# A change to a kernel

A Trainium2 kernel in raw Bass. Each change is traced through the code before it is run; then its result is given, and at the end why.

## The inputs

From the reference program:

~~~python
kernel_name = 'mk_cond_resid_d1_seqx_r4_a0b8fd'
_drawn_inputs = setup_inputs
def setup_inputs(seed: int=0):
    np.random.seed(seed)
    _w = jnp.asarray
    def _rec_inputs():
        import jax
        import jax.numpy as jnp
        _rk = jax.random.key(seed)
        x = -0.000125 + 0.9999 * jax.random.normal(jax.random.fold_in(_rk, 1), (32, 256, 256), jnp.float32)
        _lenS = 256 - jax.random.randint(jax.random.fold_in(_rk, 7), (32,), 0, max(1, 256 // 4) + 1, jnp.int32)
        _lenS2 = 256 - jax.random.randint(jax.random.fold_in(_rk, 8), (32,), 0, max(1, 256 // 4) + 1, jnp.int32)
        cond_1024 = -0.00493535 + 1.00056 * jax.random.normal(jax.random.fold_in(_rk, 11), (32, 256), jnp.float32)
        return (x, cond_1024)
    x, cond_1024 = _rec_inputs()
    def _L0_cond_setup():
        import jax, jax.numpy as jnp
        import numpy as np
        import math
        N, T, D, H = (64, 128, 256, 256)
        key = jax.random.key(seed)
        k1, k2, k3, k4 = jax.random.split(key, 4)
        x = jax.random.normal(k1, (N, T, D), dtype=jnp.float32)
        h0 = jax.random.normal(k2, (N, H), dtype=jnp.float32)
        Wx = jax.random.normal(k3, (D, 4 * H), dtype=jnp.float32) / math.sqrt(D)
        Wh = jax.random.normal(k4, (H, 4 * H), dtype=jnp.float32) / math.sqrt(H)
        b = jnp.zeros((4 * H,), dtype=jnp.float32)
        return {'x': x, 'h0': h0, 'Wx': Wx, 'Wh': Wh, 'b': b}
    _L0_cond_all = _L0_cond_setup()
    _L0_cond_in = {k: v for k, v in _L0_cond_all.items() if k in ('Wx', 'Wh', 'b')}
    del _L0_cond_all
    return {'x': x, 'cond_1024': cond_1024, 'L0_cond_Wx': _L0_cond_in['Wx'], 'L0_cond_Wh': _L0_cond_in['Wh'], 'L0_cond_b': _L0_cond_in['b']}
def setup_inputs(seed=0):
    import zlib
    import numpy as np
    out = dict(_drawn_inputs(seed))
    spreads = {'L0_cond_b': (0.0, 0.1)}
    factors = {'cond_1024': 4.679}
    for name, (base, spread) in spreads.items():
        noise = np.random.default_rng([zlib.crc32(name.encode()), seed]).standard_normal(out[name].shape)
        drawn = base * np.exp(spread * noise) if base else spread * noise
        out[name] = jnp.asarray(drawn.astype(out[name].dtype))
    for name, factor in factors.items():
        out[name] = (out[name] * factor).astype(out[name].dtype)
    return out
~~~

## The kernel

This version passes the check below.

~~~python
from contextlib import ExitStack
import concourse.bass as bass
from concourse import mybir
F32 = mybir.dt.float32
BF16 = mybir.dt.bfloat16
ACT = mybir.ActivationFunctionType
ALU = mybir.AluOpType
P = 128
B, T, D = 32, 256, 256
H = 256
GATES = 4
QUADS = P // B
HS = H // QUADS
BLOCKS = HS // 32
CHUNK = 8
SLOTS = 2
ROUND = CHUNK * SLOTS
TURNS = T // ROUND
DMA = 16 * QUADS
GATE_I, GATE_F, GATE_O, GATE_G = range(GATES)
GROUPS = ((GATE_I, 2), (GATE_G, 1), (GATE_O, 1))
def lstm_residual(nc, x, cond, Wx, Wh, bias, out):
    ctx = ExitStack()
    with ctx:
        def sb(name, shape, dt=F32):
            return ctx.enter_context(nc.sbuf_tensor(name, shape, dt))
        def sem(name):
            return ctx.enter_context(nc.semaphore(name))
        wx_sb = sb("wx_sb", [P, BLOCKS, GATES, H])
        wh_sb = sb("wh_sb", [P, BLOCKS, GATES, H])
        bias_f32 = sb("bias_f32", [P, GATES, HS])
        bias_rest = sb("bias_rest", [P, GATES, HS])
        bias_hi = sb("bias_hi", [P, GATES, HS], BF16)
        bias_mid = sb("bias_mid", [P, GATES, HS], BF16)
        bias_lo = sb("bias_lo", [P, GATES, HS], BF16)
        bias_parts = sb("bias_parts", [P, GATES, HS], BF16)
        spread = sb("spread", [P, P], BF16)
        x_sb = sb("x_sb", [P, SLOTS, CHUNK, HS])
        y_sb = sb("y_sb", [P, SLOTS, CHUNK, HS])
        cond_sb = sb("cond_sb", [P, HS])
        xT = sb("xT", [P, 2, HS])
        hT = sb("hT", [P, HS])
        h = sb("h", [P, 2, HS])
        c = sb("c", [P, HS])
        sig_if = sb("sig_if", [P, 2, HS])
        tanh_g = sb("tanh_g", [P, HS])
        sig_o = sb("sig_o", [P, HS])
        tanh_c = sb("tanh_c", [P, HS])
        fc = sb("fc", [P, HS])
        ig = sb("ig", [P, HS])
        gates = [[ctx.enter_context(nc.psum_tensor(f"gates{g}_{p}", [P, 512], F32))
                  for p in range(2)] for g in range(len(GROUPS))]
        s_wx = sem("wx_loaded")
        s_wh = sem("wh_loaded")
        s_bias = sem("bias_loaded")
        s_cond = sem("cond_loaded")
        s_x = [sem(f"x_loaded{s}") for s in range(SLOTS)]
        s_stored = [sem(f"y_stored{s}") for s in range(SLOTS)]
        s_zero = sem("zeros_written")
        s_split = sem("bias_split_steps")
        s_spread = sem("spread_ready")
        s_parts = sem("bias_parts_ready")
        s_xT = sem("xT_ready")
        s_hT = sem("hT_ready")
        s_if = sem("if_in_psum")
        s_g = sem("g_in_psum")
        s_o = sem("o_in_psum")
        s_sig_if = sem("sig_if_ready")
        s_tanh_g = sem("tanh_g_ready")
        s_sig_o = sem("sig_o_ready")
        s_tanh_c = sem("tanh_c_ready")
        s_fc = sem("fc_ready")
        s_ig = sem("ig_ready")
        s_c = sem("c_ready")
        s_h = sem("h_ready")
        s_y = sem("y_ready")
        block = ctx.enter_context(nc.Block())
        def quad(q):
            return slice(B * q, B * q + B)
        def hid(q):
            return slice(HS * q, HS * q + HS)
        @block.sync
        def _(sp):
            def load_x(t0, slot):
                for q in range(QUADS):
                    sp.dma_start(x_sb[quad(q), slot], x[:, bass.ds(t0, CHUNK), hid(q)]).then_inc(s_x[slot], 16)
            def store_y(t0, slot):
                for q in range(QUADS):
                    sp.dma_start(out[:, bass.ds(t0, CHUNK), hid(q)], y_sb[quad(q), slot]).then_inc(s_stored[slot], 16)
            load_x(0, 0)
            for q in range(QUADS):
                sp.dma_start(cond_sb[quad(q), :], cond[:, hid(q)]).then_inc(s_cond, 16)
            for q in range(QUADS):
                sp.dma_start(wh_sb[quad(q)].rearrange("r k g c -> r k (g c)"),
                             Wh[hid(q), :].rearrange("(k r) n -> r k n", k=BLOCKS)).then_inc(s_wh, 16)
            load_x(CHUNK, 1)
            with sp.Fori(0, TURNS - 1) as turn:
                t0 = turn * ROUND
                for slot in range(SLOTS):
                    sp.wait_ge(s_y, t0 + CHUNK * (slot + 1))
                    store_y(t0 + CHUNK * slot, slot)
                    load_x(t0 + CHUNK * slot + ROUND, slot)
            for slot in range(SLOTS):
                sp.wait_ge(s_y, T - ROUND + CHUNK * (slot + 1))
                store_y(T - ROUND + CHUNK * slot, slot)
            for slot in range(SLOTS):
                sp.wait_ge(s_stored[slot], DMA * (T // ROUND))
        @block.gpsimd
        def _(pool):
            nc.gpsimd.memset(spread[:, :], 1.0).then_inc(s_zero, 1)
            pool.wait_ge(s_zero, 1)
            for part in range(QUADS):
                rows = spread[quad(part), :]
                nc.gpsimd.affine_select(out=rows, in_=rows, compare_op=ALU.is_ge, fill=0.0, base=0,
                                        pattern=[[1, P]], channel_multiplier=-B).then_inc(s_zero, 1)
                pool.wait_ge(s_zero, 2 * part + 2)
                nc.gpsimd.affine_select(out=rows, in_=rows, compare_op=ALU.is_ge, fill=0.0, base=B - 1,
                                        pattern=[[-1, P]], channel_multiplier=B).then_inc(s_zero, 1)
                pool.wait_ge(s_zero, 2 * part + 3)
            nc.gpsimd.memset(h[:, 0, 0:1], 0.0).then_inc(s_spread, 1)
        @block.scalar
        def _(act):
            for q in range(QUADS):
                act.dma_start(wx_sb[quad(q)].rearrange("r k g c -> r k (g c)"),
                              Wx[hid(q), :].rearrange("(k r) n -> r k n", k=BLOCKS)).then_inc(s_wx, 16)
            act.wait_ge(s_split, 1)
            for part in range(3):
                act.dma_start(bias_f32[B * part:B * part + QUADS],
                              bias.rearrange("(g q c) -> q g c", g=GATES, q=QUADS)).then_inc(s_bias, 16)
            def step(t0, s):
                t, p = t0 + s, s % 2
                act.wait_ge(s_if, t + 1)
                nc.scalar.activation(sig_if[:, :, :], gates[0][p][:, 0:2 * HS].rearrange("p (g c) -> p g c", g=2),
                                     ACT.Sigmoid).then_inc(s_sig_if, 1)
                act.wait_ge(s_g, t + 1)
                nc.scalar.activation(tanh_g[:, :], gates[1][p][:, 0:HS], ACT.Tanh).then_inc(s_tanh_g, 1)
                act.wait_ge(s_o, t + 1)
                nc.scalar.activation(sig_o[:, :], gates[2][p][:, 0:HS], ACT.Sigmoid).then_inc(s_sig_o, 1)
                act.wait_ge(s_c, t + 1)
                nc.scalar.activation(tanh_c[:, :], c[:, :], ACT.Tanh).then_inc(s_tanh_c, 1)
            with act.Fori(0, TURNS) as turn:
                t0 = turn * ROUND
                for s in range(ROUND):
                    step(t0, s)
        @block.tensor
        def _(pe):
            def product(s, stationary, weights, first, last_sem):
                for gi, (g0, n) in enumerate(GROUPS):
                    for k in range(BLOCKS):
                        for q in range(QUADS):
                            done = nc.tensor.matmul(gates[gi][s % 2][quad(q), 0:n * HS],
                                                    stationary[:, 32 * k:32 * k + 32],
                                                    weights[:, k, g0:g0 + n, hid(q)],
                                                    start=False, stop=last_sem is not None and k == BLOCKS - 1,
                                                    skip_group_check=True)
                    if last_sem is not None:
                        done.then_inc(last_sem[gi], 1)
            def step(t0, s):
                t = t0 + s
                for gi, (g0, n) in enumerate(GROUPS):
                    nc.tensor.matmul(gates[gi][s % 2][:, 0:n * HS], spread[0:96, :],
                                     bias_parts[0:96, g0:g0 + n, :], start=True, stop=False, skip_group_check=True)
                pe.wait_ge(s_xT, t + 1)
                product(s, xT[:, s % 2, :], wx_sb, True, None)
                pe.wait_ge(s_hT, t + 1)
                product(s, hT, wh_sb, False, (s_if, s_g, s_o))
            pe.wait_ge(s_spread, 1)
            pe.wait_ge(s_parts, 3)
            pe.wait_ge(s_wx, DMA)
            pe.wait_ge(s_wh, DMA)
            with pe.Fori(0, TURNS) as turn:
                t0 = turn * ROUND
                for s in range(ROUND):
                    step(t0, s)
        @block.vector
        def _(dve):
            def transpose_x(t0, s):
                if s % CHUNK == 0:
                    slot = (s % ROUND) // CHUNK
                    dve.wait_ge(s_x[slot], (t0 + s - CHUNK * slot) * (DMA // ROUND) + DMA)
                s %= ROUND
                nc.vector.transpose(xT[:, s % 2, :], x_sb[:, s // CHUNK, s % CHUNK, :]).then_inc(s_xT, 1)
            def residual(t0, s):
                s_in = s % ROUND
                slot = s_in // CHUNK
                nc.vector.tensor_tensor(y_sb[:, slot, s_in % CHUNK, :], x_sb[:, slot, s_in % CHUNK, :],
                                        h[:, s_in % 2, :], ALU.add).then_inc(s_y, 1)
            def step(t0, s, first=False, last=False):
                t = t0 + s
                if not (last and s == ROUND - 1):
                    transpose_x(t0, s + 1)
                dve.wait_ge(s_sig_if, t + 1)
                nc.vector.tensor_tensor(fc[:, :], sig_if[:, 1, :], c[:, :], ALU.mult).then_inc(s_fc, 1)
                dve.wait_ge(s_tanh_g, t + 1)
                nc.vector.tensor_tensor(ig[:, :], sig_if[:, 0, :], tanh_g[:, :], ALU.mult).then_inc(s_ig, 1)
                dve.wait_ge(s_ig, t + 1)
                nc.vector.tensor_tensor(c[:, :], fc[:, :], ig[:, :], ALU.add).then_inc(s_c, 1)
                if not (first and s == 0):
                    prev = (s - 1) % ROUND
                    if prev % CHUNK == 0 and not first:
                        dve.wait_ge(s_stored[prev // CHUNK], t0 * (DMA // ROUND))
                    residual(t0, s - 1)
                dve.wait_ge(s_sig_o, t + 1)
                dve.wait_ge(s_tanh_c, t + 1)
                nc.vector.tensor_tensor(h[:, s % 2, :], sig_o[:, :], tanh_c[:, :], ALU.mult).then_inc(s_h, 1)
                dve.wait_ge(s_h, t + 1)
                nc.vector.transpose(hT[:, :], h[:, s % 2, :]).then_inc(s_hT, 1)
            nc.vector.memset(bias_f32[:, :, :], 0.0).then_inc(s_split, 1)
            nc.vector.memset(c[:, :], 0.0)
            dve.wait_ge(s_bias, 3 * 16)
            nc.vector.tensor_copy(bias_hi[:, :, :], bias_f32[:, :, :]).then_inc(s_split, 1)
            dve.wait_ge(s_split, 2)
            nc.vector.tensor_tensor(bias_rest[:, :, :], bias_f32[:, :, :], bias_hi[:, :, :], ALU.subtract).then_inc(s_split, 1)
            dve.wait_ge(s_split, 3)
            nc.vector.tensor_copy(bias_mid[:, :, :], bias_rest[:, :, :]).then_inc(s_split, 1)
            dve.wait_ge(s_split, 4)
            nc.vector.tensor_tensor(bias_lo[:, :, :], bias_rest[:, :, :], bias_mid[:, :, :], ALU.subtract).then_inc(s_split, 1)
            dve.wait_ge(s_split, 5)
            for part, tile in enumerate((bias_hi, bias_mid, bias_lo)):
                nc.vector.tensor_copy(bias_parts[quad(part)], tile[quad(part)]).then_inc(s_parts, 1)
            transpose_x(0, 0)
            dve.wait_ge(s_cond, DMA)
            nc.vector.transpose(hT[:, :], cond_sb[:, :]).then_inc(s_hT, 1)
            for s in range(ROUND):
                step(0, s, first=True)
            with dve.Fori(1, TURNS - 1) as turn:
                t0 = turn * ROUND
                for s in range(ROUND):
                    step(t0, s)
            for s in range(ROUND):
                step(T - ROUND, s, last=True)
            residual(T - ROUND, ROUND - 1)
_INS = ["x", "cond_1024", "L0_cond_Wx", "L0_cond_Wh", "L0_cond_b"]
def kernel(**inputs):
    import numpy as _np
    import concourse.bacc as _bacc
    from concourse import mybir as _mybir
    from concourse.bass_utils import run_bass_kernel_spmd as _run
    nc = _bacc.Bacc("TRN2", target_bir_lowering=False, num_devices=1)
    arrays, args = {}, []
    for name in _INS:
        a = _np.ascontiguousarray(inputs[name])
        arrays[f"in_{name}"] = a
        args.append(nc.dram_tensor(f"in_{name}", a.shape, _mybir.dt.from_np(a.dtype), kind="ExternalInput").ap())
    shape = arrays["in_x"].shape
    args.append(nc.dram_tensor("out_y", shape, _mybir.dt.from_np(arrays["in_x"].dtype), kind="ExternalOutput").ap())
    lstm_residual(nc, *args)
    r = _run(nc, [arrays], core_ids=[0])
    return r.results[0]["out_y"]
~~~

## The check

Each version is built for the chip and then run in the instruction-level simulator with its race detector on. The run must end, and the outputs must be finite and agree with the reference within bounds. A version can fail by a data race, a semaphore race, a deadlock, NaN or inf, wrong values, a read of memory that it has not written, or a refusal by the build. The simulator fills memory that was never written with NaN and refuses most reads of bytes that still belong to an earlier tile.

## Change 1, to the kernel above

~~~diff
--- before.py
+++ after.py
@@ -2,23 +2,33 @@
 import concourse.bass as bass
 from concourse import mybir
 F32 = mybir.dt.float32
+F16 = mybir.dt.float16
 BF16 = mybir.dt.bfloat16
+I32 = mybir.dt.int32
 ACT = mybir.ActivationFunctionType
 ALU = mybir.AluOpType
+AX_X = mybir.AxisListType.X
 P = 128
 B, T, D = 32, 256, 256
 H = 256
 GATES = 4
 QUADS = P // B
 HS = H // QUADS
-BLOCKS = HS // 32
+BLOCKS = H // P
+HB = BLOCKS * B
 CHUNK = 8
 SLOTS = 2
 ROUND = CHUNK * SLOTS
-TURNS = T // ROUND
+ROUNDS = T // ROUND
+ACT_STEPS = 4 * ROUND
 DMA = 16 * QUADS
 GATE_I, GATE_F, GATE_O, GATE_G = range(GATES)
-GROUPS = ((GATE_I, 2), (GATE_G, 1), (GATE_O, 1))
+ORDER = (GATE_G, GATE_I, GATE_F, GATE_O)
+H_SCALE = 2.0 ** 14
+W_TOP = 2.0 ** 14
+W_LEAST = 2.0 ** -20
+EXPONENT = 0x7F800000
+PARTS = 3
 def lstm_residual(nc, x, cond, Wx, Wh, bias, out):
     ctx = ExitStack()
     with ctx:
@@ -26,59 +36,90 @@
             return ctx.enter_context(nc.sbuf_tensor(name, shape, dt))
         def sem(name):
             return ctx.enter_context(nc.semaphore(name))
-        wx_sb = sb("wx_sb", [P, BLOCKS, GATES, H])
-        wh_sb = sb("wh_sb", [P, BLOCKS, GATES, H])
-        bias_f32 = sb("bias_f32", [P, GATES, HS])
-        bias_rest = sb("bias_rest", [P, GATES, HS])
-        bias_hi = sb("bias_hi", [P, GATES, HS], BF16)
-        bias_mid = sb("bias_mid", [P, GATES, HS], BF16)
-        bias_lo = sb("bias_lo", [P, GATES, HS], BF16)
-        bias_parts = sb("bias_parts", [P, GATES, HS], BF16)
-        spread = sb("spread", [P, P], BF16)
+        wx_raw = sb("wx_raw", [P, BLOCKS, GATES * H])
+        wh_raw = sb("wh_raw", [P, BLOCKS, GATES * H])
+        wx_sb = sb("wx_sb", [P, BLOCKS, BLOCKS, GATES, P])
+        wh_hi = sb("wh_hi", [P, BLOCKS, BLOCKS, GATES, P], F16)
+        wh_lo = sb("wh_lo", [P, BLOCKS, BLOCKS, GATES, P], F16)
+        w_max = sb("w_max", [P, 1])
+        w_all_max = sb("w_all_max", [P, 1])
+        w_clamped = sb("w_clamped", [P, 1])
+        w_pow2 = sb("w_pow2", [P, 1])
+        w_inv = sb("w_inv", [P, 1])
+        w_scale = sb("w_scale", [P, 1])
+        full_scale = sb("full_scale", [P, 1])
+        un_scale = sb("un_scale", [P, 1])
+        bias_raw = sb("bias_raw", [P, GATES * H])
+        bias_scaled = sb("bias_scaled", [P, BLOCKS, GATES, P])
+        bias_rest = sb("bias_rest", [P, BLOCKS, GATES, P])
+        bias_hi = sb("bias_hi", [P, BLOCKS, GATES, P], BF16)
+        bias_mid = sb("bias_mid", [P, BLOCKS, GATES, P], BF16)
+        bias_parts = sb("bias_parts", [P, BLOCKS, GATES, P], BF16)
+        ones = sb("ones", [P, CHUNK * B], BF16)
+        cond_sb = sb("cond_sb", [P, HS])
+        cond_T = sb("cond_T", [P, HB])
+        cond_scaled = sb("cond_scaled", [P, HB])
+        cond_rest = sb("cond_rest", [P, HB])
+        cond_parts = sb("cond_parts", [P, PARTS, HB], BF16)
         x_sb = sb("x_sb", [P, SLOTS, CHUNK, HS])
+        xT = sb("xT", [P, SLOTS, CHUNK, BLOCKS, B])
+        yT = sb("yT", [P, SLOTS, CHUNK, HB])
         y_sb = sb("y_sb", [P, SLOTS, CHUNK, HS])
-        cond_sb = sb("cond_sb", [P, HS])
-        xT = sb("xT", [P, 2, HS])
-        hT = sb("hT", [P, HS])
-        h = sb("h", [P, 2, HS])
-        c = sb("c", [P, HS])
-        sig_if = sb("sig_if", [P, 2, HS])
-        tanh_g = sb("tanh_g", [P, HS])
-        sig_o = sb("sig_o", [P, HS])
-        tanh_c = sb("tanh_c", [P, HS])
-        fc = sb("fc", [P, HS])
-        ig = sb("ig", [P, HS])
-        gates = [[ctx.enter_context(nc.psum_tensor(f"gates{g}_{p}", [P, 512], F32))
-                  for p in range(2)] for g in range(len(GROUPS))]
+        h_hi = sb("h_hi", [P, HB], F16)
+        h_lo = sb("h_lo", [P, HB], F16)
+        h_f32 = sb("h_f32", [P, HB])
+        c = sb("c", [P, HB])
+        tanh_g = sb("tanh_g", [P, HB])
+        sig_i = sb("sig_i", [P, HB])
+        sig_f = sb("sig_f", [P, HB])
+        sig_o = sb("sig_o", [P, HB])
+        tanh_c = sb("tanh_c", [P, HB])
+        ig = sb("ig", [P, HB])
+        fc = sb("fc", [P, HB])
+        gates = [[ctx.enter_context(nc.psum_tensor(f"gate{g}_{s}", [P, BLOCKS, CHUNK, B], F32))
+                  for g in range(GATES)] for s in range(SLOTS)]
         s_wx = sem("wx_loaded")
         s_wh = sem("wh_loaded")
         s_bias = sem("bias_loaded")
         s_cond = sem("cond_loaded")
         s_x = [sem(f"x_loaded{s}") for s in range(SLOTS)]
         s_stored = [sem(f"y_stored{s}") for s in range(SLOTS)]
-        s_zero = sem("zeros_written")
-        s_split = sem("bias_split_steps")
-        s_spread = sem("spread_ready")
-        s_parts = sem("bias_parts_ready")
+        s_wmax = sem("w_max_ready")
+        s_all_max = sem("w_all_max_ready")
+        s_scale = sem("scale_steps")
+        s_wx_scaled = sem("wx_scaled")
+        s_whi = sem("wh_hi_ready")
+        s_wlo = sem("wh_lo_ready")
+        s_zero = sem("bias_rows_zeroed")
+        s_bstep = sem("bias_split_steps")
+        s_bparts = sem("bias_parts_ready")
+        s_cstep = sem("cond_split_steps")
+        s_cparts = sem("cond_parts_ready")
+        s_czero = sem("c_zeroed")
         s_xT = sem("xT_ready")
-        s_hT = sem("hT_ready")
-        s_if = sem("if_in_psum")
-        s_g = sem("g_in_psum")
-        s_o = sem("o_in_psum")
-        s_sig_if = sem("sig_if_ready")
+        s_gate = {g: sem(f"{n}_in_psum") for g, n in zip(ORDER, "gifo")}
         s_tanh_g = sem("tanh_g_ready")
+        s_sig_i = sem("sig_i_ready")
+        s_sig_f = sem("sig_f_ready")
         s_sig_o = sem("sig_o_ready")
         s_tanh_c = sem("tanh_c_ready")
+        s_ig = sem("ig_ready")
         s_fc = sem("fc_ready")
-        s_ig = sem("ig_ready")
         s_c = sem("c_ready")
-        s_h = sem("h_ready")
+        s_hi = sem("h_hi_ready")
+        s_h = sem("h_f32_ready")
+        s_lo = sem("h_lo_ready")
+        s_yT = sem("yT_ready")
         s_y = sem("y_ready")
         block = ctx.enter_context(nc.Block())
         def quad(q):
             return slice(B * q, B * q + B)
         def hid(q):
             return slice(HS * q, HS * q + HS)
+        def by_block(raw, m):
+            return raw.rearrange("p (gq m r) -> p m gq r", m=BLOCKS, r=B)[:, m]
+        def packed(tile):
+            return tile.rearrange("p g (q r) -> p (g q) r", r=B)
         @block.sync
         def _(sp):
             def load_x(t0, slot):
@@ -87,149 +128,241 @@
             def store_y(t0, slot):
                 for q in range(QUADS):
                     sp.dma_start(out[:, bass.ds(t0, CHUNK), hid(q)], y_sb[quad(q), slot]).then_inc(s_stored[slot], 16)
+            for q in range(0, QUADS, 2):
+                sp.dma_start(wh_raw[quad(q)], Wh[hid(q), :].rearrange("(k r) n -> r k n", k=BLOCKS)).then_inc(s_wh, 16)
             load_x(0, 0)
             for q in range(QUADS):
                 sp.dma_start(cond_sb[quad(q), :], cond[:, hid(q)]).then_inc(s_cond, 16)
-            for q in range(QUADS):
-                sp.dma_start(wh_sb[quad(q)].rearrange("r k g c -> r k (g c)"),
-                             Wh[hid(q), :].rearrange("(k r) n -> r k n", k=BLOCKS)).then_inc(s_wh, 16)
+            for q in range(0, QUADS, 2):
+                sp.dma_start(wx_raw[quad(q)], Wx[hid(q), :].rearrange("(k r) n -> r k n", k=BLOCKS)).then_inc(s_wx, 16)
             load_x(CHUNK, 1)
-            with sp.Fori(0, TURNS - 1) as turn:
+            with sp.Fori(0, ROUNDS - 1) as turn:
                 t0 = turn * ROUND
                 for slot in range(SLOTS):
-                    sp.wait_ge(s_y, t0 + CHUNK * (slot + 1))
+                    sp.wait_ge(s_xT, turn * SLOTS + slot + 1)
+                    load_x(t0 + ROUND + CHUNK * slot, slot)
+                    sp.wait_ge(s_y, turn * SLOTS + slot + 1)
                     store_y(t0 + CHUNK * slot, slot)
-                    load_x(t0 + CHUNK * slot + ROUND, slot)
             for slot in range(SLOTS):
-                sp.wait_ge(s_y, T - ROUND + CHUNK * (slot + 1))
+                sp.wait_ge(s_y, (ROUNDS - 1) * SLOTS + slot + 1)
                 store_y(T - ROUND + CHUNK * slot, slot)
             for slot in range(SLOTS):
-                sp.wait_ge(s_stored[slot], DMA * (T // ROUND))
+                sp.wait_ge(s_stored[slot], DMA * ROUNDS)
         @block.gpsimd
         def _(pool):
-            nc.gpsimd.memset(spread[:, :], 1.0).then_inc(s_zero, 1)
-            pool.wait_ge(s_zero, 1)
-            for part in range(QUADS):
-                rows = spread[quad(part), :]
-                nc.gpsimd.affine_select(out=rows, in_=rows, compare_op=ALU.is_ge, fill=0.0, base=0,
-                                        pattern=[[1, P]], channel_multiplier=-B).then_inc(s_zero, 1)
-                pool.wait_ge(s_zero, 2 * part + 2)
-                nc.gpsimd.affine_select(out=rows, in_=rows, compare_op=ALU.is_ge, fill=0.0, base=B - 1,
-                                        pattern=[[-1, P]], channel_multiplier=B).then_inc(s_zero, 1)
-                pool.wait_ge(s_zero, 2 * part + 3)
-            nc.gpsimd.memset(h[:, 0, 0:1], 0.0).then_inc(s_spread, 1)
+            nc.gpsimd.memset(bias_raw[:, :], 0.0).then_inc(s_zero, 1)
+            pool.wait_ge(s_wmax, 1)
+            nc.gpsimd.partition_all_reduce(w_all_max[:, :], w_max[:, :], P, bass.bass_isa.ReduceOp.max).then_inc(s_all_max, 1)
+            nc.gpsimd.memset(ones[:, :], 1.0).then_inc(s_bstep, 1)
+            pool.wait_ge(s_bias, 16 * PARTS)
+            pool.wait_ge(s_scale, 6)
+            for m in range(BLOCKS):
+                nc.gpsimd.tensor_scalar(packed(bias_scaled[:, m]), by_block(bias_raw[:, :], m), full_scale[:, 0:1],
+                                        None, ALU.mult).then_inc(s_bstep, 1)
+            pool.wait_ge(s_bstep, 3)
+            nc.gpsimd.tensor_copy(bias_hi[:], bias_scaled[:]).then_inc(s_bstep, 1)
+            pool.wait_ge(s_bstep, 4)
+            nc.gpsimd.tensor_tensor(bias_rest[:], bias_scaled[:], bias_hi[:], ALU.subtract).then_inc(s_bstep, 1)
+            pool.wait_ge(s_bstep, 5)
+            nc.gpsimd.tensor_copy(bias_mid[:], bias_rest[:]).then_inc(s_bstep, 1)
+            pool.wait_ge(s_bstep, 6)
+            nc.gpsimd.tensor_tensor(bias_parts[:], bias_rest[:], bias_mid[:], ALU.subtract).then_inc(s_bstep, 1)
+            pool.wait_ge(s_bstep, 7)
+            nc.gpsimd.tensor_copy(bias_parts[quad(0)], bias_hi[quad(0)]).then_inc(s_bparts, 1)
+            nc.gpsimd.tensor_copy(bias_parts[quad(1)], bias_mid[quad(1)]).then_inc(s_bparts, 1)
         @block.scalar
         def _(act):
-            for q in range(QUADS):
-                act.dma_start(wx_sb[quad(q)].rearrange("r k g c -> r k (g c)"),
-                              Wx[hid(q), :].rearrange("(k r) n -> r k n", k=BLOCKS)).then_inc(s_wx, 16)
-            act.wait_ge(s_split, 1)
-            for part in range(3):
-                act.dma_start(bias_f32[B * part:B * part + QUADS],
-                              bias.rearrange("(g q c) -> q g c", g=GATES, q=QUADS)).then_inc(s_bias, 16)
+            for q in range(1, QUADS, 2):
+                act.dma_start(wh_raw[quad(q)], Wh[hid(q), :].rearrange("(k r) n -> r k n", k=BLOCKS)).then_inc(s_wh, 16)
+            for q in range(1, QUADS, 2):
+                act.dma_start(wx_raw[quad(q)], Wx[hid(q), :].rearrange("(k r) n -> r k n", k=BLOCKS)).then_inc(s_wx, 16)
+            act.wait_ge(s_zero, 1)
+            for part in range(PARTS):
+                act.dma_start(bias_raw[B * part:B * part + 1, :], bias.rearrange("(a n) -> a n", a=1)).then_inc(s_bias, 16)
+            act.wait_ge(s_scale, 7)
+            act.wait_ge(s_wx, DMA)
+            for k in range(BLOCKS):
+                nc.scalar.activation(packed(wx_sb[:, k, 0]), by_block(wx_raw[:, k], 0), ACT.Copy,
+                                     scale=full_scale[:, 0:1]).then_inc(s_wx_scaled, 1)
+            for k in range(BLOCKS):
+                for m in range(BLOCKS):
+                    nc.scalar.activation(packed(wh_hi[:, k, m]), by_block(wh_raw[:, k], m), ACT.Copy,
+                                         scale=w_scale[:, 0:1]).then_inc(s_whi, 1)
+            unscale = act.alloc_register("unscale")
+            act.reg_load(unscale, un_scale[0:1, 0:1])
             def step(t0, s):
-                t, p = t0 + s, s % 2
-                act.wait_ge(s_if, t + 1)
-                nc.scalar.activation(sig_if[:, :, :], gates[0][p][:, 0:2 * HS].rearrange("p (g c) -> p g c", g=2),
-                                     ACT.Sigmoid).then_inc(s_sig_if, 1)
-                act.wait_ge(s_g, t + 1)
-                nc.scalar.activation(tanh_g[:, :], gates[1][p][:, 0:HS], ACT.Tanh).then_inc(s_tanh_g, 1)
-                act.wait_ge(s_o, t + 1)
-                nc.scalar.activation(sig_o[:, :], gates[2][p][:, 0:HS], ACT.Sigmoid).then_inc(s_sig_o, 1)
+                t, slot, col = t0 + s, s % ROUND // CHUNK, s % CHUNK
+                for g, func, dst, done in ((GATE_G, ACT.Tanh, tanh_g, s_tanh_g), (GATE_I, ACT.Sigmoid, sig_i, s_sig_i),
+                                           (GATE_F, ACT.Sigmoid, sig_f, s_sig_f), (GATE_O, ACT.Sigmoid, sig_o, s_sig_o)):
+                    act.wait_ge(s_gate[g], t + 1)
+                    nc.scalar.activation(dst[:, :].rearrange("p (m b) -> p m b", m=BLOCKS), gates[slot][g][:, :, col, :],
+                                         func, scale=unscale).then_inc(done, 1)
                 act.wait_ge(s_c, t + 1)
                 nc.scalar.activation(tanh_c[:, :], c[:, :], ACT.Tanh).then_inc(s_tanh_c, 1)
-            with act.Fori(0, TURNS) as turn:
-                t0 = turn * ROUND
-                for s in range(ROUND):
+            with act.Fori(0, T // ACT_STEPS) as turn:
+                t0 = turn * ACT_STEPS
+                for s in range(ACT_STEPS):
                     step(t0, s)
         @block.tensor
         def _(pe):
-            def product(s, stationary, weights, first, last_sem):
-                for gi, (g0, n) in enumerate(GROUPS):
+            def project(slot, g, m):
+                dst = gates[slot][g][:, m, :, :]
+                for k in range(BLOCKS):
+                    nc.tensor.matmul(dst, wx_sb[:, k, m, g], xT[:, slot, :, k, :],
+                                     start=(m == 0 and k == 0), stop=False, skip_group_check=True)
+            def add_bias(slot, g, m):
+                return nc.tensor.matmul(gates[slot][g][:, m, :, :], bias_parts[:, m, g],
+                                 ones[:, :].rearrange("p (s b) -> p s b", b=B),
+                                 start=False, stop=False, skip_group_check=True)
+            def accumulate(slot, col, g, weights, state, done=None):
+                for m in range(BLOCKS):
                     for k in range(BLOCKS):
-                        for q in range(QUADS):
-                            done = nc.tensor.matmul(gates[gi][s % 2][quad(q), 0:n * HS],
-                                                    stationary[:, 32 * k:32 * k + 32],
-                                                    weights[:, k, g0:g0 + n, hid(q)],
-                                                    start=False, stop=last_sem is not None and k == BLOCKS - 1,
-                                                    skip_group_check=True)
-                    if last_sem is not None:
-                        done.then_inc(last_sem[gi], 1)
-            def step(t0, s):
-                t = t0 + s
-                for gi, (g0, n) in enumerate(GROUPS):
-                    nc.tensor.matmul(gates[gi][s % 2][:, 0:n * HS], spread[0:96, :],
-                                     bias_parts[0:96, g0:g0 + n, :], start=True, stop=False, skip_group_check=True)
-                pe.wait_ge(s_xT, t + 1)
-                product(s, xT[:, s % 2, :], wx_sb, True, None)
-                pe.wait_ge(s_hT, t + 1)
-                product(s, hT, wh_sb, False, (s_if, s_g, s_o))
-            pe.wait_ge(s_spread, 1)
-            pe.wait_ge(s_parts, 3)
-            pe.wait_ge(s_wx, DMA)
-            pe.wait_ge(s_wh, DMA)
-            with pe.Fori(0, TURNS) as turn:
-                t0 = turn * ROUND
+                        last = nc.tensor.matmul(gates[slot][g][:, m, col, :], weights[:, k, m, g], state[:, quad(k)],
+                                                start=False, stop=done is not None, skip_group_check=True)
+                if done is not None:
+                    last.then_inc(done, 1)
+            def step(turn, s, last=False):
+                t, slot, col = turn * ROUND + s, s // CHUNK, s % CHUNK
+                pe.wait_ge(s_hi, t)
+                for g in ORDER[:3]:
+                    accumulate(slot, col, g, wh_hi, h_hi)
+                    accumulate(slot, col, g, wh_lo, h_hi)
+                pe.wait_ge(s_lo, t)
+                for g in ORDER[:3]:
+                    accumulate(slot, col, g, wh_hi, h_lo, s_gate[g])
+                g = ORDER[3]
+                accumulate(slot, col, g, wh_hi, h_hi)
+                accumulate(slot, col, g, wh_lo, h_hi)
+                accumulate(slot, col, g, wh_hi, h_lo, s_gate[g])
+                if not (last and slot == SLOTS - 1):
+                    project_ahead(turn, s)
+            def project_ahead(turn, s):
+                slot, col = s // CHUNK, s % CHUNK
+                if col == 0:
+                    pe.wait_ge(s_xT, turn * SLOTS + slot + 2)
+                project(1 - slot, ORDER[col // BLOCKS], col % BLOCKS)
+                add_bias(1 - slot, ORDER[col // BLOCKS], col % BLOCKS)
+            pe.wait_ge(s_wx_scaled, 2 * BLOCKS)
+            pe.wait_ge(s_xT, 1)
+            for g in ORDER:
+                for m in range(BLOCKS):
+                    project(0, g, m)
+            pe.wait_ge(s_cparts, PARTS)
+            pe.wait_ge(s_whi, BLOCKS * BLOCKS)
+            pe.wait_ge(s_wlo, BLOCKS * BLOCKS)
+            for g in ORDER:
+                for part in range(PARTS):
+                    accumulate(0, 0, g, wh_hi, cond_parts[:, part])
+                    accumulate(0, 0, g, wh_lo, cond_parts[:, part])
+            pe.wait_ge(s_bparts, 2)
+            for g in ORDER:
+                for m in range(BLOCKS):
+                    last = add_bias(0, g, m)
+                last.then_inc(s_gate[g], 1)
+            project_ahead(0, 0)
+            for s in range(1, ROUND):
+                step(0, s)
+            with pe.Fori(1, ROUNDS - 1) as turn:
                 for s in range(ROUND):
-                    step(t0, s)
+                    step(turn, s)
+            for s in range(ROUND):
+                step(ROUNDS - 1, s, last=True)
         @block.vector
         def _(dve):
-            def transpose_x(t0, s):
-                if s % CHUNK == 0:
-                    slot = (s % ROUND) // CHUNK
-                    dve.wait_ge(s_x[slot], (t0 + s - CHUNK * slot) * (DMA // ROUND) + DMA)
-                s %= ROUND
-                nc.vector.transpose(xT[:, s % 2, :], x_sb[:, s // CHUNK, s % CHUNK, :]).then_inc(s_xT, 1)
-            def residual(t0, s):
-                s_in = s % ROUND
-                slot = s_in // CHUNK
-                nc.vector.tensor_tensor(y_sb[:, slot, s_in % CHUNK, :], x_sb[:, slot, s_in % CHUNK, :],
-                                        h[:, s_in % 2, :], ALU.add).then_inc(s_y, 1)
-            def step(t0, s, first=False, last=False):
-                t = t0 + s
-                if not (last and s == ROUND - 1):
-                    transpose_x(t0, s + 1)
-                dve.wait_ge(s_sig_if, t + 1)
-                nc.vector.tensor_tensor(fc[:, :], sig_if[:, 1, :], c[:, :], ALU.mult).then_inc(s_fc, 1)
+            def transpose_x(slot, loads):
+                dve.wait_ge(s_x[slot], DMA * loads)
+                nc.vector.transpose(xT[:, slot].rearrange("p t k b -> p (t k b)"),
+                                    x_sb[:, slot].rearrange("p t c -> p (t c)")).then_inc(s_xT, 1)
+            def residual(t, s):
+                slot, col = s // CHUNK, s % CHUNK
+                dve.wait_ge(s_h, t + 1)
+                nc.vector.scalar_tensor_tensor(yT[:, slot, col], h_f32[:, :], 1.0 / H_SCALE,
+                                               xT[:, slot, col].rearrange("p k b -> p (k b)"),
+                                               ALU.mult, ALU.add).then_inc(s_yT, 1)
+            def transpose_y(t_next, slot):
+                dve.wait_ge(s_yT, t_next)
+                nc.vector.transpose(y_sb[:, slot].rearrange("p t c -> p (t c)"),
+                                    yT[:, slot].rearrange("p t c -> p (t c)")).then_inc(s_y, 1)
+            def step(turn, s, first=False, last=False):
+                t, slot, col = turn * ROUND + s, s // CHUNK, s % CHUNK
+                if not (first and s == 0):
+                    residual(t - 1, (s - 1) % ROUND)
+                if col == 0 and not (last and slot == SLOTS - 1):
+                    transpose_x(1 - slot, turn + 1 + slot)
+                if col == 1 and not (first and slot == 0):
+                    wait_stored(turn - 1 if slot == 0 else turn, 1 - slot)
+                    transpose_y(t - 1, 1 - slot)
                 dve.wait_ge(s_tanh_g, t + 1)
-                nc.vector.tensor_tensor(ig[:, :], sig_if[:, 0, :], tanh_g[:, :], ALU.mult).then_inc(s_ig, 1)
+                dve.wait_ge(s_sig_i, t + 1)
+                nc.vector.tensor_tensor(ig[:, :], tanh_g[:, :], sig_i[:, :], ALU.mult).then_inc(s_ig, 1)
+                dve.wait_ge(s_sig_f, t + 1)
+                nc.vector.tensor_tensor(fc[:, :], sig_f[:, :], c[:, :], ALU.mult).then_inc(s_fc, 1)
                 dve.wait_ge(s_ig, t + 1)
+                dve.wait_ge(s_fc, t + 1)
                 nc.vector.tensor_tensor(c[:, :], fc[:, :], ig[:, :], ALU.add).then_inc(s_c, 1)
-                if not (first and s == 0):
-                    prev = (s - 1) % ROUND
-                    if prev % CHUNK == 0 and not first:
-                        dve.wait_ge(s_stored[prev // CHUNK], t0 * (DMA // ROUND))
-                    residual(t0, s - 1)
                 dve.wait_ge(s_sig_o, t + 1)
                 dve.wait_ge(s_tanh_c, t + 1)
-                nc.vector.tensor_tensor(h[:, s % 2, :], sig_o[:, :], tanh_c[:, :], ALU.mult).then_inc(s_h, 1)
+                nc.vector.scalar_tensor_tensor(h_hi[:, :], sig_o[:, :], H_SCALE, tanh_c[:, :],
+                                               ALU.mult, ALU.mult).then_inc(s_hi, 1)
+                nc.vector.scalar_tensor_tensor(h_f32[:, :], sig_o[:, :], H_SCALE, tanh_c[:, :],
+                                               ALU.mult, ALU.mult).then_inc(s_h, 1)
+                dve.wait_ge(s_hi, t + 1)
                 dve.wait_ge(s_h, t + 1)
-                nc.vector.transpose(hT[:, :], h[:, s % 2, :]).then_inc(s_hT, 1)
-            nc.vector.memset(bias_f32[:, :, :], 0.0).then_inc(s_split, 1)
-            nc.vector.memset(c[:, :], 0.0)
-            dve.wait_ge(s_bias, 3 * 16)
-            nc.vector.tensor_copy(bias_hi[:, :, :], bias_f32[:, :, :]).then_inc(s_split, 1)
-            dve.wait_ge(s_split, 2)
-            nc.vector.tensor_tensor(bias_rest[:, :, :], bias_f32[:, :, :], bias_hi[:, :, :], ALU.subtract).then_inc(s_split, 1)
-            dve.wait_ge(s_split, 3)
-            nc.vector.tensor_copy(bias_mid[:, :, :], bias_rest[:, :, :]).then_inc(s_split, 1)
-            dve.wait_ge(s_split, 4)
-            nc.vector.tensor_tensor(bias_lo[:, :, :], bias_rest[:, :, :], bias_mid[:, :, :], ALU.subtract).then_inc(s_split, 1)
-            dve.wait_ge(s_split, 5)
-            for part, tile in enumerate((bias_hi, bias_mid, bias_lo)):
-                nc.vector.tensor_copy(bias_parts[quad(part)], tile[quad(part)]).then_inc(s_parts, 1)
-            transpose_x(0, 0)
+                nc.vector.tensor_tensor(h_lo[:, :], h_f32[:, :], h_hi[:, :], ALU.subtract).then_inc(s_lo, 1)
+            def wait_stored(turn, slot):
+                if isinstance(turn, int) and turn == 0:
+                    return
+                dve.wait_ge(s_stored[slot], turn * DMA)
+            nc.vector.memset(c[:, :], 0.0).then_inc(s_czero, 1)
+            dve.wait_ge(s_wh, DMA)
+            nc.vector.tensor_reduce(w_max[:, :], wh_raw[:, :, :].rearrange("p k n -> p (k n)"), AX_X, ALU.max,
+                                    apply_absolute_value=True).then_inc(s_wmax, 1)
             dve.wait_ge(s_cond, DMA)
-            nc.vector.transpose(hT[:, :], cond_sb[:, :]).then_inc(s_hT, 1)
+            nc.vector.transpose(cond_T[:, :], cond_sb[:, :]).then_inc(s_cstep, 1)
+            transpose_x(0, 1)
+            dve.wait_ge(s_all_max, 1)
+            nc.vector.tensor_scalar(w_clamped[:, :], w_all_max[:, :], W_LEAST, None, ALU.max).then_inc(s_scale, 1)
+            dve.wait_ge(s_scale, 1)
+            nc.vector.tensor_scalar(w_pow2[:, :].bitcast(I32), w_clamped[:, :].bitcast(I32), EXPONENT, None,
+                                    ALU.bitwise_and).then_inc(s_scale, 1)
+            dve.wait_ge(s_scale, 2)
+            nc.vector.reciprocal(w_inv[:, :], w_pow2[:, :]).then_inc(s_scale, 1)
+            nc.vector.tensor_scalar(un_scale[:, :], w_pow2[:, :], 1.0 / (W_TOP * H_SCALE), None, ALU.mult).then_inc(s_scale, 1)
+            dve.wait_ge(s_scale, 4)
+            nc.vector.tensor_scalar(w_scale[:, :], w_inv[:, :], W_TOP, None, ALU.mult).then_inc(s_scale, 1)
+            nc.vector.tensor_scalar(full_scale[:, :], w_inv[:, :], W_TOP * H_SCALE, None, ALU.mult).then_inc(s_scale, 1)
+            dve.wait_ge(s_scale, 6)
+            nc.vector.tensor_copy(w_clamped[:, :], full_scale[:, :]).then_inc(s_scale, 1)
+            dve.wait_ge(s_wx, DMA)
+            for k in range(BLOCKS):
+                nc.vector.tensor_scalar(packed(wx_sb[:, k, 1]), by_block(wx_raw[:, k], 1), full_scale[:, 0:1],
+                                        None, ALU.mult).then_inc(s_wx_scaled, 1)
+            dve.wait_ge(s_cstep, 1)
+            nc.vector.tensor_scalar(cond_scaled[:, :], cond_T[:, :], H_SCALE, None, ALU.mult).then_inc(s_cstep, 1)
+            dve.wait_ge(s_cstep, 2)
+            nc.vector.tensor_copy(cond_parts[:, 0], cond_scaled[:, :]).then_inc(s_cparts, 1)
+            dve.wait_ge(s_cparts, 1)
+            nc.vector.tensor_tensor(cond_rest[:, :], cond_scaled[:, :], cond_parts[:, 0], ALU.subtract).then_inc(s_cstep, 1)
+            dve.wait_ge(s_cstep, 3)
+            nc.vector.tensor_copy(cond_parts[:, 1], cond_rest[:, :]).then_inc(s_cparts, 1)
+            dve.wait_ge(s_cparts, 2)
+            nc.vector.tensor_tensor(cond_parts[:, 2], cond_rest[:, :], cond_parts[:, 1], ALU.subtract).then_inc(s_cparts, 1)
+            for k in range(BLOCKS):
+                for m in range(BLOCKS):
+                    dve.wait_ge(s_whi, k * BLOCKS + m + 1)
+                    nc.vector.scalar_tensor_tensor(packed(wh_lo[:, k, m]), by_block(wh_raw[:, k], m), w_scale[:, 0:1],
+                                                   packed(wh_hi[:, k, m]), ALU.mult, ALU.subtract).then_inc(s_wlo, 1)
+            dve.wait_ge(s_czero, 1)
             for s in range(ROUND):
                 step(0, s, first=True)
-            with dve.Fori(1, TURNS - 1) as turn:
-                t0 = turn * ROUND
+            with dve.Fori(1, ROUNDS - 1) as turn:
                 for s in range(ROUND):
-                    step(t0, s)
+                    step(turn, s)
             for s in range(ROUND):
-                step(T - ROUND, s, last=True)
-            residual(T - ROUND, ROUND - 1)
+                step(ROUNDS - 1, s, last=True)
+            residual(T - 1, ROUND - 1)
+            wait_stored(ROUNDS - 1, SLOTS - 1)
+            transpose_y(T, SLOTS - 1)
 _INS = ["x", "cond_1024", "L0_cond_Wx", "L0_cond_Wh", "L0_cond_b"]
 def kernel(**inputs):
     import numpy as _np
~~~

### Trace

1. Diff hunks in order.
- Constants: `BLOCKS = H // P` = 2, `HB` = 64, `ROUNDS` = 16, `ACT_STEPS` = 64.
- Buffers: raw weights, scaled fp32 `wx_sb`, fp16 `wh_hi`/`wh_lo`, scale columns, bias and cond parts, chunk-sized `xT`, `yT`, `y_sb`, transposed state.
- PSUM: eight tensors `gates[slot][g]` of [128, 2, 8, 32] fp32.
- Semaphores: new setup ones, one per gate; `s_xT` and `s_y` now count chunks.
- SP: weights split with ACT; the x load now waits for `s_xT`.
- Pool: max over partitions, bias split. ACT: weight scaling, register scale, five activations per step.
- PE: `project`, `add_bias`, `accumulate`. DVE: scales, splits, chunk transposes, residual, cell.

2. Space. One gate tensor is 2·8·32·4 = 2048 bytes, one bank; eight fill PSUM exactly. SBUF: the raw weights take 16 KiB, `wx_sb` 8 KiB, the fp16 pair 8 KiB, and the rest a few dozen KiB, far below the limit.

3. Layout. Weight partition 32q+r, block k holds row 64q+32k+r. The 32×32 block transpose puts x[b, 64q+32k+r] at `xT[32q+r, slot, t, k, b]`. They match. `by_block` splits n = 256g+64q+32m+r into gq (16), m (2), r (32), and `packed` writes (g q) r, so output partition 32q+r of block m is hidden 64q+32m+r. The state `[:, quad(k)]` uses the same layout, so recurrence closes.

4. Scales. `s_scale`: clamp 1; exponent mask 2; reciprocal and `un_scale` 3, 4; `w_scale`, `full_scale` 5, 6; copy 7. Each reader waits first: 1, 2, 4, 6, with Pool at 6 and ACT at 7. The mask constant is 255·2^23, exact as an integer or as fp32. Largest scaled weight is below 2^15 and |h|·2^14 is at most 16384, both inside fp16. PSUM holds 2^28/pow2 times the gate and `un_scale` is pow2/2^28. The values agree.

5. Is the bias counted once? Rows 0, 32, 64 of zeroed `bias_raw` get the bias after `s_zero`. `bias_parts` is first the low part everywhere, then quads 0 and 1 take hi and mid; quad 2 keeps lo. With all-ones moving data the three rows sum once, the other rows are zero. `s_bstep`: ones plus two multiplies make 3, then 4, 5, 6, 7, each awaited before dependent work; `s_bias` must reach 48. `ones` is ordered to PE through those waits and `s_bparts`.

6. Setup splits. `wx_sb` gets two increments from ACT (m=0) and two from DVE (m=1); PE waits for 4, the total, which no subset can meet. `s_wh` and `s_wx` total 64 over two queues and are awaited at 64. `wh_lo` waits for `s_whi` k·2+m+1, in ACT's issue order. ACT reads `wh_raw` after `s_scale` 7, which follows DVE's `s_wh` wait. Cond parts: `s_cstep` 1, 2, 3 and `s_cparts` 1, 2, 3 cover each read-after-write. Setup has no cycle: ACT issues the bias DMAs before it waits for scales, and Pool's reduction depends only on DVE's `s_wmax`.

7. PSUM flags. `project(m=0, k=0)` starts and clears the whole bank's bits; m=1 then finds clear bits and overwrites, later matmuls add. The Trainium skill states this behaviour on the PSUM page: bits are cleared bank-wide, and an unset bit means overwrite. Columns 0..7 of a chunk project (g,0),(g,1),(i,0)…(o,1) into the other slot: eight jobs, all gates ready for the next chunk. Does the start of m=0 destroy a live sum? At chunk j column 0 the other bank holds chunk j−1, whose last ACT reads precede `s_hi` = t. It is dead.

8. Bank conflict between ACT and PE. ACT reads `gates[slot][g]` after the gate's last `accumulate`. PE next writes other gates' banks or slot 1−slot. It returns after `s_hi` ≥ t+1, and DVE issued that write after `s_sig_o` t+1; ACT issues in FIFO order, and DVE also awaited tanh g, sig i and sig f. No overlap. For t=0 the increments come from the last `add_bias` of each gate; `stop` was never set there, but every write is ordered and `skip_group_check=True` is given.

9. State buffers. DVE overwrites `h_hi` at step t after sig_o t+1, which needs `s_gate[O]`, on PE's last reader of `h_hi` and `h_lo`; matmuls complete in program order. ACT overwrites `tanh_g` only after the next gate signal, which PE issues after `s_lo`, after both h products. `c` is rewritten after `s_fc`, and ACT's earlier tanh read was awaited. `s_czero` covers the first read.

10. xT reuse. Chunk j column 0: `residual(t - 1)` reads `xT[1-slot]` column 7, then `transpose_x` writes that slot without a wait for that read. Is it a race? It is a write after a read on DVE. The Trainium skill calls this queue strict FIFO and says that a following op starts when the pipe is empty, while its stale-data warning concerns reads after writes. The earlier op has consumed its inputs, so the order holds. PE's projection reads of chunk j−1 happened in chunk j−2, before later gate signals that DVE awaited.

11. DMA counts. Turn 0 slot 0 transposes slot 1 with loads 1 (64); slot 1 transposes slot 0 with loads 2 (128). Turn 15 slot 0 needs 16·64 = 1024; slot 1 is skipped. SP reloads slot after `s_xT` 2·turn+slot+1, when that transpose is done, and issues rounds 1..15. PE waits 2·turn+slot+2, reaching 32 at turn 15, the total produced.

12. Output counts. At chunk j column 1, t−1 = 8j residuals are required and 8j+1 issued. Turn 1 slot 0 waits for 0 stores, slot 1 for 64; turn 7 slot 0 waits 6·64 for slot 1, matching rounds 0..5. At the end `s_stored[1]` 960, then `s_yT` 256. `s_y` totals 32.

13. Could SP hold DVE up? Before loading (turn+1, 0) SP needs `s_y` = 2·turn, produced at turn's column 1, before DVE wants that load at column 8. Before loading (turn+1, 1) it needs `s_y` 2·turn+1, produced at column 9. Both precede the need, so no cycle forms.

14. Operands. fp16 weights meet bf16 cond parts, both 2-byte; fp32 meets fp32 in the projection. Pool never touches PSUM. ACT takes an fp32 register scale through `reg_load` after `s_scale` 7; the Trainium skill does not say how the builder treats this, so some doubt remains. Precision: hi+lo fp16 with only lo·lo dropped, and cond in three bf16 parts, near fp32.

15. Weighing: no count, bank or layout fails. The riskiest new access is the overwrite of `xT` right behind the residual, closed by DVE's in-order issue; next are the other-slot projections, closed by `pe.wait_ge(s_hi, t)`. The residual risk is builder acceptance of the register scale or the partition reduction. The forecast is a pass.

Verdict before the run: it passes the check (chance of passing: 76 in 100).

### Result

The version was refused by the build.

~~~text
AssertionError: regs_load/values_load source must be int, got in_.dtype = float32. HW TENSOR_LOAD bitcasts raw bytes into an untyped register; a float source would be bit-reinterpreted as int and is almost certainly a bug — tensor_copy to an int tile first.
  line 380, in kernel: lstm_residual(nc, *args)
  line 173, in lstm_residual: @block.scalar
  line 192, in _: act.reg_load(unscale, un_scale[0:1, 0:1])
~~~

## Trying a fix

The message says that a register load takes an integer source, because the register is untyped, and that `in_.dtype` was float32. Its line 192 is `act.reg_load(unscale, un_scale[0:1, 0:1])`, which the change added; `un_scale` comes from `sb` with the default F32. Step 14 named the register scale as a doubt but not this dtype rule. The register feeds only `scale=unscale` in the gate activations. A repair has to hand them the same fp32 value, pow2/2^28. A numeric copy to an integer tile would turn this small fraction into a whole number. A per-partition operand needs no register: `un_scale` is written on all P partitions by increment 4 of `s_scale`, and ACT already waits for 7. The weight activations use this form with `full_scale[:, 0:1]` and `w_scale[:, 0:1]`. No other `reg_load` is printed.

~~~diff
--- before.py
+++ after.py
@@ -189,6 +189,4 @@
                     nc.scalar.activation(packed(wh_hi[:, k, m]), by_block(wh_raw[:, k], m), ACT.Copy,
                                          scale=w_scale[:, 0:1]).then_inc(s_whi, 1)
-            unscale = act.alloc_register("unscale")
-            act.reg_load(unscale, un_scale[0:1, 0:1])
             def step(t0, s):
                 t, slot, col = t0 + s, s % ROUND // CHUNK, s % CHUNK
@@ -197,5 +195,5 @@
                     act.wait_ge(s_gate[g], t + 1)
                     nc.scalar.activation(dst[:, :].rearrange("p (m b) -> p m b", m=BLOCKS), gates[slot][g][:, :, col, :],
-                                         func, scale=unscale).then_inc(done, 1)
+                                         func, scale=un_scale[:, 0:1]).then_inc(done, 1)
                 act.wait_ge(s_c, t + 1)
                 nc.scalar.activation(tanh_c[:, :], c[:, :], ACT.Tanh).then_inc(s_tanh_c, 1)
~~~

The refused load is gone, and the gate activations take their scale from an fp32 column in the form the weight activations already use. The column is complete before ACT passes `s_scale` 7 and is never rewritten, so no count or buffer changes. The first refusal ended the build inside the scalar block, so faults in the tensor or vector blocks may still be hidden: the fp16 by bf16 products, the bitcast mask, or the unwaited reuse of `xT`. A pass is likelier than not. Chance of passing: 77 in 100.

The patched version failed with a data race.

~~~text
RaceCondition: Single-core race (core 0)
WRITE(xT) without proper synchronization with prior op READ(xT) which is DVE instruction #79, but this WRITE is only synchronized with DVE instructions through #77.
Prior Instruction I-3829 : DVE TensorScalarPtr wait:S[h_f32_ready]>=8 out=[dt.float32@yT_set+448:[[1024, 128], [1, 64]]] in=[dt.float32@h_f32_set:[[64, 128], [1, 64]], 0.00006103515625, dt.float32@xT_set+448:[[1024, 128], [1, 64]]] op0=AluOpType.mult reverse0=False op1=AluOpType.add reverse1=False apply_transpose=False is_tensor_scalar_addr=False is_scalar_tensor_tensor=True is_tensor_tensor_scan=False negate_second_output=False  update:S[yT_ready]++1
Current Instruction I-3831 : DVE StreamTranspose wait:S[x_loaded0]>=128 out=[dt.float32@xT_set:[[1024, 128], [1, 512]]] in=[dt.float32@x_sb_set:[[1024, 128], [1, 512]]]  update:S[xT_ready]++1
~~~

### A second try, on top of the first

The build refusal is gone and the run reached `t` = 8, so the first cause held; a fault that it hid now shows. The message sets a write of `xT` from offset 0, the transpose waiting for `x_loaded0` at 128, against a read at `xT` offset 448, which is column 7 of slot 0. That read is `residual(7, 7)`, DVE #79, while the write is synchronized only through #77. Steps 10 and 15 took DVE issue order as enough. The wait for `s_x` says nothing of the residual, whose completion raises `s_yT`; the wait in `transpose_y` comes one step later. The change let one transpose overwrite a whole slot of `xT` right behind this reader. At column 0 residuals 0 to t-1 are issued, so `s_yT` must reach `t` before `transpose_x`. Inside the residual's guard, the wait skips step 0. The other DVE overwrites in the step follow awaited `s_tanh_c` results.

~~~diff
--- before.py
+++ after.py
@@ -286,4 +286,6 @@
                 if not (first and s == 0):
                     residual(t - 1, (s - 1) % ROUND)
+                    if col == 0:
+                        dve.wait_ge(s_yT, t)
                 if col == 0 and not (last and slot == SLOTS - 1):
                     transpose_x(1 - slot, turn + 1 + slot)
~~~

Each residual adds one to `s_yT`, so the count is exactly `t` once the residual just issued has ended: 8 at the reported place, 16 at the next chunk, 248 at the last. The counted residual precedes the wait on DVE and needs only `s_h` = t, already produced, so no cycle forms. No buffer or count changes. The remaining risk is a fault past `t` = 8, in slot reuse, the store waits or precision; the recount finds none. Chance of passing: 87 in 100.

The patched version passed the check.

The run confirms both patches in the simulator: the column scale builds with values within bounds, and the `xT` race is gone; nothing was run on a chip. The patch cures the fault and gives up any overlap of `residual` with `transpose_x`. Its last wait, 248, guards no transpose. "The other DVE overwrites in the step follow awaited `s_tanh_c` results" is false of `c`: `dve.wait_ge(s_fc, t + 1)` guards it. The change's register is given up.

## Why change 1 failed

The build accepts only an integer source for a register load; the rule is known from its message, and the kernel before the change had no such load. The activation's per-partition scale operand carries the same fp32 value and needs none.

The run then showed a second fault. On DVE, an overwrite of what DVE has just read needs a wait on something ordered after the last reader's completion, or an explicit drain. The Trainium skill's VectorE page says that a held instruction starts only when every earlier Vector instruction has finished, and that one which is not held may start earlier, so issue order on DVE is not that proof. Before the change only PE read `xT`: the residual read `x_sb`, and DVE reached each rewrite of `xT` only after PE's gate signals, by way of the awaited activations. The change made `residual` a Vector reader of `xT`, directly in front of the transpose that rewrites the slot.

On a chip. The build refuses this version, so no program exists and nothing reaches a chip.

The trace in hindsight. Step 14 reached the deciding line and left it: "ACT takes an fp32 register scale through `reg_load`", with builder treatment named as a remaining doubt. It checked which semaphore preceded the load but not whether a float32 source is legal. The declaration shows the dtype, and `.bitcast(I32)` on `w_pow2` and `w_clamped` shows that raw-bit work is declared as integer elsewhere. The weight activations already showed a form of scale that needs no register.

Step 10 found the right pair and asked whether it is a race, but took issue order for completion, and step 15 repeated that it was "closed by DVE's in-order issue". The run of the first try refuted both. Step 12 had already counted the residuals issued against `s_yT`, so the count that the wait needed was at hand. Steps 4 and 11, on the scale values and the load counts, hold.

To carry over. When a change adds a register load from a tile, check the dtype of the source as it is passed (`in_.dtype` in the message), since this builder accepts only an integer one; a scale for an activation can go in as a per-partition column instead. When a change makes DVE overwrite what it has just read, look for a wait on that reader's completion, or on something ordered after it, or for an explicit drain, for issue order does not supply it.
